# A change to a kernel

A Trainium2 kernel in Tile. Each change is traced through the code before it is run; then its result is given, and at the end why.

## The inputs

From the reference program:

~~~python
kernel_name = 'mk_flamingo_gated_d4_seqx_r4_a2a067'
~~~

The reference program's inputs, by name, type and shape:

~~~text
x: float32 [16, 128, 256]
ctx_1024: float32 [16, 128, 256]
fside_Bx1xSxS2_0: float32 [16, 1, 128, 128]
mask_BxSxS2_bk0: bool [16, 128, 128]
mask_BxS2_bk0: bool [16, 128]
g_xattn: float32 [4]
g_ffn: float32 [4]
L0_xattn_Wq: float32 [256, 256]
L0_xattn_bq: float32 [256]
L0_xattn_Wk: float32 [256, 256]
L0_xattn_bk: float32 [256]
L0_xattn_Wv: float32 [256, 256]
L0_xattn_bv: float32 [256]
L0_xattn_Wo: float32 [256, 256]
L0_xattn_bo: float32 [256]
L0_ffn_router_w: float32 [8, 256]
L0_ffn_gate_w: float32 [8, 704, 256]
L0_ffn_up_w: float32 [8, 704, 256]
L0_ffn_down_w: float32 [8, 256, 704]
L1_xattn_Wq: float32 [256, 256]
L1_xattn_bq: float32 [256]
L1_xattn_Wk: float32 [256, 256]
L1_xattn_bk: float32 [256]
L1_xattn_Wv: float32 [256, 256]
L1_xattn_bv: float32 [256]
L1_xattn_Wout: float32 [256, 256]
L1_xattn_bout: float32 [256]
L1_ffn_gate_w: float32 [8, 256]
L1_ffn_gate_bias: float32 [8]
L1_ffn_w1: float32 [8, 512, 256]
L1_ffn_w2: float32 [8, 256, 512]
L1_ffn_w3: float32 [8, 512, 256]
L1_ffn_sw1: float32 [512, 256]
L1_ffn_sw2: float32 [256, 512]
L1_ffn_sw3: float32 [512, 256]
L2_xattn_Wq: float32 [256, 256]
L2_xattn_bq: float32 [256]
L2_xattn_Wk: float32 [256, 256]
L2_xattn_bk: float32 [256]
L2_xattn_Wv: float32 [256, 256]
L2_xattn_bv: float32 [256]
L2_xattn_Wo: float32 [256, 256]
L2_xattn_bo: float32 [256]
L2_ffn_phi_w: float32 [2048, 256]
L2_ffn_phi_b: float32 [2048]
L2_ffn_expert_w: float32 [64, 256, 256]
L2_ffn_expert_b: float32 [64, 256]
L3_xattn_W_Q: float32 [256, 1024]
L3_xattn_W_K: float32 [256, 1024]
L3_xattn_W_V: float32 [256, 1024]
L3_xattn_W_O: float32 [1024, 256]
L3_ffn_Wq: float32 [256, 512]
L3_ffn_bq: float32 [512]
L3_ffn_bn_gamma: float32 [64]
L3_ffn_bn_beta: float32 [64]
L3_ffn_sub_key0: float32 [32, 32]
L3_ffn_sub_key1: float32 [32, 32]
L3_ffn_expert_down: float32 [256, 256]
L3_ffn_expert_up: float32 [256, 256]
~~~

## The kernel

This version passes the check below. Parts that the changes do not touch are left out, as marked.

~~~python
from contextlib import ExitStack
import numpy as np
import concourse.bacc as bacc
import concourse.bass as bass
import concourse.tile as tile
from concourse import mybir
from concourse._compat import with_exitstack
from concourse.bass_utils import run_bass_kernel_spmd
from concourse.masks import make_identity
F32 = mybir.dt.float32
I32 = mybir.dt.int32
BF16 = mybir.dt.bfloat16
AF = mybir.ActivationFunctionType
ALU = mybir.AluOpType
AX = mybir.AxisListType
P = 128
B, S, D = 16, 128, 256
NH = 16
NG, GT = 4, 512
ENGINES = {mybir.EngineType.PE, mybir.EngineType.Activation, mybir.EngineType.DVE, mybir.EngineType.Pool}
HUGE = 2.0 ** 100
SENT = -1.0e30
FOUND = 1.0e30
# ... lines 24 to 29 stand in the diff
    const = ctx.enter_context(tc.tile_pool(name="const", bufs=1))
    resid = ctx.enter_context(tc.tile_pool(name="resid", bufs=1))
    xtp = ctx.enter_context(tc.tile_pool(name="xtp", bufs=4))
    wp = ctx.enter_context(tc.tile_pool(name="wp", bufs=4))
    small = ctx.enter_context(tc.tile_pool(name="small", bufs=6))
    row = ctx.enter_context(tc.tile_pool(name="row", bufs=4))
    psum = ctx.enter_context(tc.tile_pool(name="psum", bufs=8, space=bass.MemoryType.PSUM))
    def bank(name):
        return psum.tile([P, 512], F32, tag="ps", name=name)
    def broadcast(ap, n):
        return ap.rearrange("(o n) -> o n", o=1).to_broadcast([P, n])
    xb = [resid.tile([P, D], F32, tag=f"x{b}", name=f"x{b}") for b in range(B)]
    def load_x(b):
        nc.sync.dma_start(out=xb[b], in_=a["x"][b])
    for b in range(2):
        load_x(b)
    gates = const.tile([P, 8], F32, name="gates")
    nc.sync.dma_start(out=gates[:, 0:4], in_=broadcast(a["g_xattn"], 4))
    nc.sync.dma_start(out=gates[:, 4:8], in_=broadcast(a["g_ffn"], 4))
    nc.scalar.activation(gates, gates, AF.Tanh)
    def gate_x(layer):
        return gates[:, layer : layer + 1]
    def gate_f(layer):
        return gates[:, 4 + layer : 5 + layer]
    ident = const.tile([P, P], F32, name="ident")
    make_identity(nc, ident)
    nhalf = const.tile([P, 1], F32, name="nhalf")
    nc.gpsimd.memset(nhalf, -0.5)
    ones = const.tile([P, P], F32, name="ones")
    nc.gpsimd.memset(ones, 1.0)
    before = const.tile([P, P], F32, name="before")
    nc.gpsimd.affine_select(
        out=before, in_=ones, compare_op=ALU.is_gt, fill=0.0, base=0, pattern=[[1, P]], channel_multiplier=-1
    )
    def counting(n, step, name):
        i = const.tile([P, n], I32, name=f"{name}i")
        nc.gpsimd.iota(i, pattern=[[step, n]], base=0, channel_multiplier=0)
        f = const.tile([P, n], F32, name=name)
        nc.vector.tensor_copy(f, i)
        return f
    count = counting(P, 1, "count")
    steps = counting(16, P, "steps")
    tiles = counting(2 * B, P, "tiles")
    parti = const.tile([P, 1], I32, name="parti")
    nc.gpsimd.iota(parti, pattern=[[0, 1]], base=0, channel_multiplier=1)
    part = const.tile([P, 1], F32, name="part")
    nc.vector.tensor_copy(part, parti)
    pari = const.tile([P, 1], I32, name="pari")
    nc.vector.tensor_scalar(pari, parti, 4, 1, ALU.arith_shift_right, ALU.bitwise_and)
    parity = const.tile([P, 2], F32, name="parity")
    nc.vector.tensor_copy(parity[:, 1:2], pari)
    nc.vector.tensor_scalar(parity[:, 0:1], parity[:, 1:2], -1.0, 1.0, ALU.mult, ALU.add)
    part1 = const.tile([P, 1], F32, name="part1")
    nc.vector.tensor_scalar(part1, part, 1.0, None, ALU.add)
    sparei = const.tile([P, NBLK1], I32, name="sparei")
    nc.gpsimd.iota(sparei, pattern=[[P, NBLK1]], base=2 * B * S + 1, channel_multiplier=1)
    spare = const.tile([P, NBLK1], F32, name="spare")
    nc.vector.tensor_copy(spare, sparei)
    normed = [tc.dram_tile([B * S, D], F32, name=f"normed{i}") for i in range(2)]
    spill = tc.dram_tile([B, P, 2048], F32, name="spill")
    results = [tc.dram_tile([(2 * B + n) * S, D], F32, name=f"results{i}") for i, n in enumerate((NBLK0, NBLK1))]
    def load_slot(src, cols, name, queue=nc.sync):
        t = wp.tile([P, WSLOT], F32, tag="w", name=name)
        queue.dma_start(out=t[:, 0:cols], in_=src)
        return t
    aw = {}
    def load_attention(layer):
        t = wp.tile([P, WSLOT], F32, tag="w", name=f"aw{layer}")
        src = a[f"aw{layer}"]
        nc.sync.dma_start(out=t[:, 0:2560], in_=src[:, 0:2560])
        nc.sync.dma_start(out=t[:, 3340:3596], in_=broadcast(a[f"bv{layer}"], D))
        tgbo = t[:, 3072:3328]
        nc.sync.dma_start(out=tgbo, in_=broadcast(a[f"bo{layer}"], D))
        wo = t[:, 2560:3072].rearrange("p (c m) -> p c m", c=2)
        bqk = t[:, 3328:3332].rearrange("p (n c) -> p n c", n=2)
        for i in range(2):
            for j in range(4):
                r = slice(64 * i + 16 * j, 64 * i + 16 * (j + 1))
                part = src[32 * j : 32 * j + 16, :]
                nc.sync.dma_start(
# ... lines 110 to 119 left out
        nc.vector.tensor_scalar(tgbo, tgbo, gate_x(layer), None, ALU.mult)
        packed = []
        for n, at in enumerate((3600, 0)):
# ... lines 123 to 129 left out
        aw[layer] = dict(
# ... lines 131 to 134 left out
    ctxp = ctx.enter_context(tc.tile_pool(name="ctxp", bufs=2))
    ctxT = {}
    def load_context(g):
        t = ctxp.tile([P, 2, GT], F32, tag="ctxT", name="ctxT")
        nc.sync.dma_start(out=t, in_=a["ctxT"][:, :, g * GT : (g + 1) * GT])
        ctxT[g] = t
# ... lines 141 to 145 left out
    def rsqrt(dst, src, eps):
        n = src.shape[-1]
        ve = small.tile([P, n], F32, tag=f"ve{n}", name="ve")
        nc.gpsimd.tensor_scalar(ve, src, eps, 1.0, ALU.add, ALU.mult)
        nc.gpsimd.tensor_tensor(dst, ve, nhalf.to_broadcast([P, n]), ALU.pow)
    def mean_rstd(src, eps=1e-5):
        st = small.tile([P, 6], F32, tag="st", name="st")
        nc.vector.bn_stats(out=st, in_=src)
# ... lines 154 to 158 left out
    def transposed(src, dst):
        pt = bank("pt")
        for c in range(2):
            nc.tensor.transpose(pt[:, c * P : (c + 1) * P], src[:, c * P : (c + 1) * P], ident)
        nc.scalar.copy(dst, pt[:, 0:256].rearrange("p (c t) -> p c t", c=2))
    class Norm:
# ... lines 165 to 169 left out
        def apply(self, b):
            mv, rs = self.known.pop(b)
            xn = self.keep[b] if self.keep is not None else row.tile([P, D], F32, tag="xn", name="xn")
            nc.vector.tensor_scalar(xn, xb[b], mv[:, 0:1], rs, ALU.subtract, ALU.mult)
            if self.store is not None:
# ... lines 175 to 195 left out
    def xattn64(layer, wqk, wvo, bias, after=()):
# ... lines 197 to 201 left out
        with ExitStack() as es:
            gp = es.enter_context(tc.tile_pool(name=f"qkv{layer}", bufs=2))
            ap = es.enter_context(tc.tile_pool(name=f"att{layer}", bufs=2))
            kTs, qTs, vs, xnTs, probs, oTs = {}, {}, {}, {}, {}, {}
            def keys(g, c):
                if c == 0:
                    if g + 1 < NG:
                        load_context(g + 1)
                    kTs[g] = wp.tile([P, WSLOT], F32, tag="w", name="kT")[:, 0:4096].rearrange("p (c t) -> p c t", c=8)
# ... lines 211 to 291 left out
            def output(b):
# ... lines 293 to 296 left out
                add_gated(b, po[:, 0:D], gate_x(layer))
# ... lines 298 to 320 left out
    def xattn16(layer, bias=None, after=None, joining=None):
        w = aw[layer]
        G = 2
        gt = G * S
        after, logits, choose = after
        with ExitStack() as es:
            gp = es.enter_context(tc.tile_pool(name=f"qkv{layer}", bufs=2))
            ap = es.enter_context(tc.tile_pool(name=f"att{layer}", bufs=2))
# ... lines 329 to 353 left out
            def value_rows(b):
# ... lines 355 to 365 left out
                if b % 4 == 3 and (b // 4 + 2 <= NG or layer < 2):
# ... lines 367 to 382 left out
            def fetch(b):
                src, picks, _ = joining
                joined[b] = []
                for i in range(picks):
                    y = gp.tile([P, D], F32, tag=f"got{i}", name=f"got{i}", bufs=4)
                    r0 = (i * B + b) * S
                    nc.sync.dma_start(out=y, in_=src[r0 : r0 + S, :])
# ... lines 390 to 398 left out
            def scores(b):
# ... lines 400 to 411 left out
                for j in range(4):
                    sc = banks[j].rearrange("p (c k) -> p c k", c=4)
                    if bias is None:
# ... lines 415 to 425 left out
            def exps(b):
# ... lines 427 to 429 left out
                for j, sc in enumerate(tiles):
                    e = sc
                    if bias is None:
# ... lines 433 to 440 left out
            def normalise(b):
                rec = sums.pop(b)
                nc.vector.reciprocal(rec, rec)
                if bias is not None:
# ... lines 445 to 448 left out
            def turn(b):
                for j, e in enumerate(probs[b]):
# ... lines 451 to 454 left out
                    if bias is None and j % 2 == 0:
# ... lines 456 to 478 left out
            def add(b):
                add_gated(b, outs.pop(b)[:, 0:D], gate_x(layer))
            added = {}
            bias_load = bias_make = None
            if bias is not None:
# ... lines 484 to 486 left out
            sign = 1.0 if bias is None else -1.0
            if joining is not None:
                for b in range(3):
                    fetch(b)
            stages = (
# ... lines 492 to 495 left out
                (0, join if joining is not None else None),
# ... lines 497 to 512 left out
            with tc.manual_schedule(engines=ENGINES):
                for t in range(-1, B + 9):
                    for lag, stage in stages:
# ... lines 516 to 520 left out
                        if stage is not None and 0 <= t - lag < B:
# ... lines 522 to 532 left out
    class Routing:
        def __init__(self, layer, pool, npicks, nblk, wr):
            self.layer, self.pool, self.nblk, self.wr = layer, pool, nblk, wr
# ... lines 536 to 554 left out
        def solve(self):
            nblk, cum = self.nblk, self.cum
            with tc.tile_pool(name=f"solve{self.layer}", bufs=1) as pool:
                self.fill(pool, nblk, cum)
        def fill(self, pool, nblk, cum):
            pn = bank("pn")
            nc.tensor.matmul(pn[:, 0:8], lhsT=ones, rhs=cum[:, B, :], start=True, stop=True)
            rank = bank("rank")
            nc.tensor.matmul(
                rank[:, 0 : B * 8], lhsT=before, rhs=self.all.rearrange("p b e -> p (b e)"), start=True, stop=False
            )
            nc.tensor.matmul(
                rank[:, 0 : B * 8], lhsT=ones, rhs=cum[:, 0:B, :].rearrange("p b e -> p (b e)"),
                start=False, stop=True,
            )
            over = pool.tile([P, 8, 16], F32, name="over")
            ends = []
            for i in range(4):
                t = pool.tile([P, 16], F32, tag=f"ends{i}", name=f"ends{i}")
                nc.gpsimd.memset(t[:, 0:8], 0.0)
                ends.append(t)
            nc.vector.tensor_tensor(
                over, pn[:, 0:8].unsqueeze(2).to_broadcast([P, 8, 16]),
                steps.unsqueeze(1).to_broadcast([P, 8, 16]), ALU.is_gt,
            )
            nc.vector.tensor_reduce(ends[0][:, 8:16], over, AX.X, ALU.add)
            for i in range(3):
                nc.vector.tensor_tensor(
                    ends[i + 1][:, 8:16], ends[i][:, 8:16], ends[i][:, 8 - (1 << i) : 16 - (1 << i)], ALU.add
                )
            end = ends[3]
            place = pool.tile([P, B, 8], F32, name="place")
            nc.vector.scalar_tensor_tensor(
                place, end[:, 7:15].unsqueeze(1).to_broadcast([P, B, 8]), float(P),
                rank[:, 0 : B * 8].rearrange("p (b e) -> p b e", e=8), ALU.mult, ALU.add,
            )
            n = len(self.masks)
            at = pool.tile([P, n, B], F32, name="at")
            for i, m in enumerate(self.masks):
                own = pool.tile([P, B, 8], F32, tag="own", name="own")
                nc.vector.tensor_tensor(own, place, m, ALU.mult)
                nc.vector.tensor_reduce(at[:, i, :], own, AX.X, ALU.add)
            ati = pool.tile([P, n * B], I32, name="ati")
            nc.vector.tensor_copy(ati, at.rearrange("p n b -> p (n b)"))
            blki = pool.tile([P, n * B], I32, name="blki")
            nc.vector.tensor_scalar(blki, ati, 7, None, ALU.arith_shift_right)
            rowi = pool.tile([P, n * B], I32, name="rowi")
            nc.vector.tensor_scalar(rowi, ati, P - 1, None, ALU.bitwise_and)
            blk = pool.tile([P, n * B], F32, name="blk")
            nc.vector.tensor_copy(blk, blki)
            row = pool.tile([P, n * B], F32, name="row")
            nc.vector.tensor_copy(row, rowi)
            inblk = pool.tile([P, n * B, nblk], F32, name="inblk")
            nc.vector.tensor_tensor(
                inblk, blk.unsqueeze(2).to_broadcast([P, n * B, nblk]),
                count[:, 0:nblk].unsqueeze(1).to_broadcast([P, n * B, nblk]), ALU.is_equal,
            )
            high = pool.tile([P, n * B, nblk], BF16, name="high")
            nc.vector.tensor_tensor(
                high, inblk, tiles[:, 0 : n * B].unsqueeze(2).to_broadcast([P, n * B, nblk]), ALU.mult
            )
            low = pool.tile([P, n * B, nblk], BF16, name="low")
            nc.vector.tensor_scalar(low, inblk, part1, None, ALU.mult)
            found = bank("found")
            for i in range(n * B):
                hot = pool.tile([P, P], BF16, tag="hot", name="hot", bufs=4)
                nc.vector.tensor_scalar(hot, count, row[:, i : i + 1], None, ALU.is_equal)
                for k, t in enumerate((high, low)):
                    nc.tensor.matmul(
                        found[:, 0:nblk], lhsT=hot, rhs=t[:, i, :],
                        start=(i == 0 and k == 0), stop=(i == n * B - 1 and k == 1),
                    )
            tok = pool.tile([P, nblk], I32, name="tok")
            nc.vector.tensor_scalar(tok, found[:, 0:nblk], -1.0, None, ALU.add)
            self.source = self.pool.tile([P, nblk], I32, name="source")
            nc.vector.tensor_scalar(self.source, tok, B * S - 1, None, ALU.bitwise_and)
            idle = pool.tile([P, nblk], F32, name="idle")
            nc.vector.scalar_tensor_tensor(idle, found[:, 0:nblk], 0.0, spare[:, 0:nblk], ALU.is_equal, ALU.mult)
            self.target = self.pool.tile([P, nblk], I32, name="target")
            nc.vector.tensor_tensor(self.target, tok, idle, ALU.add)
            past = pool.tile([P, nblk, 8], F32, name="past")
            nc.vector.tensor_tensor(
                past, end[:, 8:16].unsqueeze(1).to_broadcast([P, nblk, 8]),
                count[:, 0:nblk].unsqueeze(2).to_broadcast([P, nblk, 8]), ALU.is_le,
            )
            expert = pool.tile([P, nblk], F32, name="expert")
            nc.vector.tensor_reduce(expert, past, AX.X, ALU.add)
# ... lines 642 to 648 stand in the diff
        table = src.rearrange("e p c -> (e p) c")
        cuts = [(i0, min(256, inter - i0)) for i0 in range(0, inter, 256)]
        with ExitStack() as es:
            mp = es.enter_context(tc.tile_pool(name=f"moe{layer}", bufs=2))
            weights, tokens, hidden, hiddenT = {}, {}, {}, {}
            def fetch(out, of, rows, j):
                nc.gpsimd.indirect_dma_start(
                    out=out, out_offset=None, in_=of,
                    in_offset=bass.IndirectOffsetOnAxis(ap=rows[:, j : j + 1], axis=0),
                )
            def load(j):
                w = wp.tile([P, WSLOT], F32, tag="w", name=f"we{layer}")
                fetch(w[:, 0:width], table, routing.rows, j)
                xr = mp.tile([P, D], F32, tag="xr", name="xr", bufs=3)
                fetch(xr, normed[layer], routing.source, j)
                weights[j], tokens[j] = w, xr
            def turn_tokens(j):
                xT = mp.tile([P, 2, P], F32, tag="xT", name="xT")
                transposed(tokens[j], xT)
                tokens[j] = xT
            def gate_up(j, cut):
                i0, m = cut
                wgu = weights[j][:, 0 : 4 * inter].rearrange("p (g c i) -> p c g i", g=2, c=2)
                if i0 == 0:
                    hidden[j] = mp.tile([P, inter], F32, tag="h", name="h")
                pg = bank("pg")
                for k in range(2):
                    nc.tensor.matmul(
                        pg[:, 0 : 2 * m].rearrange("p (g i) -> p g i", g=2), lhsT=tokens[j][:, k, :],
                        rhs=wgu[:, k, :, i0 : i0 + m], start=(k == 0), stop=(k == 1),
                    )
                sg = mp.tile([P, 256], F32, tag="sg", name="sg", bufs=3)
                nc.scalar.activation(sg[:, 0:m], pg[:, 0:m], AF.Silu)
                nc.vector.tensor_tensor(hidden[j][:, i0 : i0 + m], sg[:, 0:m], pg[:, m : 2 * m], ALU.mult)
            def turn_hidden(j):
                h = hidden.pop(j)
                hT = mp.tile([P, nic, P], F32, tag="hT", name="hT")
                for c0 in range(0, nic, 4):
                    pt = bank("pt")
                    n = min(4, nic - c0)
                    for c in range(n):
                        m = min(P, inter - (c0 + c) * P)
                        nc.tensor.transpose(
                            pt[0:m, c * P : (c + 1) * P], h[:, (c0 + c) * P : (c0 + c) * P + m], ident
                        )
                    full = min(n, inter // P - c0)
                    nc.scalar.copy(hT[:, c0 : c0 + full, :], pt[:, 0 : full * P].rearrange("p (c t) -> p c t", c=full))
                    if full < n:
                        nc.vector.tensor_copy(hT[0:m, c0 + full, :], pt[0:m, full * P : n * P])
                hiddenT[j] = hT
            def down(j):
                wd = weights.pop(j)[:, 4 * inter : width].rearrange("p (c d) -> p c d", c=nic)
                hT = hiddenT.pop(j)
                pd = bank("pd")
                for ic in range(nic):
                    m = min(P, inter - ic * P)
                    nc.tensor.matmul(
                        pd[:, 0:D], lhsT=hT[0:m, ic, :], rhs=wd[0:m, ic, :], start=(ic == 0), stop=(ic == nic - 1)
                    )
                y = mp.tile([P, D], F32, tag="y", name="y", bufs=3)
                nc.vector.tensor_copy(y, pd[:, 0:D])
                i = nc.gpsimd.indirect_dma_start(
                    out=results[layer], in_=y, in_offset=None,
                    out_offset=bass.IndirectOffsetOnAxis(ap=routing.target[:, j : j + 1], axis=0),
# ... lines 713 to 734 stand in the diff
        wd = t[:, 4 * inter : 4 * inter + nic * D].rearrange("p (c d) -> p c d", c=nic)
        with tc.tile_pool(name="shared", bufs=2) as mp:
            hTs = {}
            def gate_up(g):
                hTs[g] = mp.tile([P, nic, GT], F32, tag="hT", name="hT")
                for ic in range(nic):
                    ps = [bank("pg"), bank("pu")]
                    for i in range(2):
                        for k in range(2):
                            nc.tensor.matmul(
                                ps[i], lhsT=wgu[:, i, k, ic * P : (ic + 1) * P], rhs=xnT[g][:, k, :],
                                start=(k == 0), stop=(k == 1),
                            )
                    sg = mp.tile([P, GT], F32, tag="sg", name="sg", bufs=3)
                    nc.scalar.activation(sg, ps[0], AF.Silu)
                    nc.vector.tensor_tensor(hTs[g][:, ic, :], sg, ps[1], ALU.mult)
            def down(g):
                hT = hTs.pop(g)
                for i in range(4):
                    pd = bank("pd")
                    for ic in range(nic):
                        nc.tensor.matmul(
                            pd[:, 0:D], lhsT=hT[:, ic, i * S : (i + 1) * S], rhs=wd[:, ic, :],
                            start=(ic == 0), stop=(ic == nic - 1),
                        )
                    add_gated(4 * g + i, pd[:, 0:D], gate)
            pipeline(NG, gate_up, down)
    def attention_ffn0():
        with tc.tile_pool(name="r0", bufs=1) as rp:
            wr = rp.tile([P, 2, 8], F32, name="wr0")
            nc.sync.dma_start(out=wr, in_=a["rw0"])
            routing = Routing(0, rp, 1, NBLK0, wr)
            vals = [rp.tile([P, 16], F32, tag=f"lg{i}", name=f"lg{i}") for i in range(2)]
            for t in vals:
                nc.gpsimd.memset(t, SENT)
            turned = {}
            def into(b):
                turned[b] = rp.tile([P, 2, P], F32, tag="rT", name="rT", bufs=2)
                return turned[b]
            def logits(b):
                nc.vector.tensor_copy(vals[b % 2][:, 0:8], routing.logits(b, turned.pop(b)))
            def choose(b):
# ... lines 777 to 783 stand in the diff
            wr = rp.tile([P, 2, 8], F32, name="wr1")
            nc.sync.dma_start(out=wr, in_=a["rw1"])
            gb = rp.tile([P, 8], F32, name="gb1")
            nc.sync.dma_start(out=gb, in_=broadcast(a["gb1"], 8))
            routing = Routing(1, rp, 2, NBLK1, wr)
            vals = [rp.tile([P, 16], F32, tag=f"lg{i}", name=f"lg{i}") for i in range(2)]
            for t in vals:
                nc.gpsimd.memset(t, SENT)
            weights = [const.tile([P, B], F32, tag=f"wt{i}", name=f"wt{i}") for i in range(2)]
            xnT = {}
            into = in_groups(xnT, 4, lambda: xtp.tile([P, 2, GT], F32, tag="xnT", name="xnT"))
            known = {}
            def logits(b):
                pr = routing.logits(b, xnT[b // 4][:, :, b % 4 * S : (b % 4 + 1) * S])
                red = small.tile([P, 1], F32, tag="red1", name="red")
                nc.vector.tensor_reduce(red, pr, AX.X, ALU.max, negate=True)
                lg = small.tile([P, 8], F32, tag="lg1", name="lg")
                tot = small.tile([P, 1], F32, tag="tot1", name="tot")
                nc.scalar.activation(lg, pr, AF.Exp, bias=red, accum_out=tot)
                known[b] = lg, tot
            def choose(b):
                lg, tot = known.pop(b)
                nc.vector.reciprocal(tot, tot)
                nc.vector.scalar_tensor_tensor(vals[b % 2][:, 0:8], lg, tot, gb, ALU.mult, ALU.add)
                nc.vector.tensor_tensor(tot, tot, gate_f(1), ALU.mult)
                routing.choose(b, vals[b % 2])
                for t, m in zip(weights, routing.masks):
                    own = small.tile([P, 8], F32, tag="own1", name="own")
                    nc.vector.scalar_tensor_tensor(own, lg, tot, m[:, b, :], ALU.mult, ALU.mult)
                    nc.vector.tensor_reduce(t[:, b : b + 1], own, AX.X, ALU.add)
            attention1((Norm(into, store=normed[1]), logits, choose), joining)
            ws = load_slot(a["we1"][8], 3072, "ws")
# ... lines 816 to 822 stand in the diff
            kept = es.enter_context(ExitStack())
            kp = kept.enter_context(tc.tile_pool(name="keep", bufs=1))
            keep = [kp.tile([P, D], F32, tag=f"k{b}", name=f"k{b}") for b in range(B)]
            norm, xnT = norm_stage(keep)
            attention2((norm, None, None), joining)
            yp = es.enter_context(tc.tile_pool(name="soft", bufs=1))
            pb = yp.tile([P, 2048], F32, name="phib")
            nc.sync.dma_start(out=pb, in_=broadcast(a["phib"], 2048))
            phi = load_slot(a["phi"], 4096, "phi")[:, 0:4096].rearrange("p (c n) -> p c n", c=2)
            yt = [yp.tile([P, 2, D], F32, tag=f"yt{c}", name=f"yt{c}") for c in range(8)]
            top = yp.tile([P, B, 2, 32], F32, name="top")
            xtT, ews, ebs, xs, xsT = {}, {}, {}, {}, {}
            def load_experts(n):
                ews[n] = load_slot(a["ew2"][n], 4096, f"ew{n}")[:, 0:4096].rearrange("p (e c d) -> p e c d", e=8, c=2)
            def slots_norm(n, dp):
                for m in range(0 if n == 0 else n + 2, min(8, n + 3)):
                    load_experts(m)
                ebs[n] = dp.tile([P, 2, D], F32, tag="eb", name="eb", bufs=2)
                for i in range(2):
                    e0 = 8 * n + 4 * i
                    nc.sync.dma_start(
                        out=ebs[n][:, i, :], in_=a["eb2"][e0 : e0 + 4].unsqueeze(1).to_broadcast([4, 32, D])
                    )
                pt = bank("pt")
                for i in range(2):
                    c = n % 4 * 2 + i
                    for k in range(2):
                        nc.tensor.transpose(
                            pt[:, i * D + k * P : i * D + (k + 1) * P], xtT[n // 4][:, k, c * P : (c + 1) * P], ident
                        )
                t = dp.tile([P, 2, D], F32, tag="xs", name="xs", bufs=2)
                nc.vector.tensor_scalar(t, pt.rearrange("p (i d) -> p i d", i=2), -33000.0, 65000.0, ALU.max, ALU.min)
                mv = small.tile([P, 2, 2], F32, tag="mv2", name="mv2")
                for i in range(2):
                    st = small.tile([P, 6], F32, tag="st", name="st")
                    nc.vector.bn_stats(out=st, in_=t[:, i, :])
                    nc.vector.bn_aggr(out=mv[:, i, :], in_=st)
                rs = small.tile([P, 2], F32, tag="rs2", name="rs2")
                rsqrt(rs, mv[:, :, 1], 1e-5)
                nm = small.tile([P, 2], F32, tag="nm2", name="nm2")
                nc.vector.scalar_tensor_tensor(nm, mv[:, :, 0], -1.0, rs, ALU.mult, ALU.mult)
                for i in range(2):
                    nc.scalar.activation(t[:, i, :], t[:, i, :], AF.Tanh, bias=nm[:, i : i + 1], scale=rs[:, i : i + 1])
                xs[n] = t
            def slots_turn(n, dp):
                x = xs.pop(n)
                pt = bank("pt")
                for i in range(2):
                    for k in range(2):
                        c = 2 * i + k
                        nc.tensor.transpose(pt[:, c * P : (c + 1) * P], x[:, i, k * P : (k + 1) * P], ident)
                t = dp.tile([P, 4, P], F32, tag="xsT", name="xsT", bufs=2)
                nc.scalar.copy(t, pt.rearrange("p (c t) -> p c t", c=4))
                xsT[n] = t
            def slots_expert(n, dp):
                t = xsT.pop(n)
                py = bank("py")
                for i in range(2):
                    for k in range(2):
                        for j in range(4):
                            nc.tensor.matmul(
                                py[32 * j : 32 * (j + 1), i * D : (i + 1) * D],
                                lhsT=t[:, 2 * i + k, 32 * j : 32 * (j + 1)],
                                rhs=ews[n][:, 4 * i + j, k, :], start=(k == 0), stop=(k == 1),
                            )
                nc.vector.tensor_tensor(yt[n], py.rearrange("p (i d) -> p i d", i=2), ebs.pop(n), ALU.add)
            slots = (slots_norm, slots_turn, slots_expert)
            cws = {}
            def fetch(n):
                cw = wp.tile([P, WSLOT], F32, tag="w", name="cw")[:, 0:4096].rearrange("p (i m) -> p i m", i=2)
                nc.sync.dma_start(out=cw, in_=spill[2 * n : 2 * n + 2].rearrange("i p m -> p i m"))
                for i in range(2):
                    cws[2 * n + i] = cw[:, i, :]
            with ExitStack() as es2:
                dp = es2.enter_context(tc.tile_pool(name="disp", bufs=3))
                acc, ds = {}, {}
                def dispatch(u):
                    hf, b = divmod(u, B)
                    lg = dp.tile([P, 1024], F32, tag="lg", name="lg", bufs=2)
                    tok = slice((b % 4) * S, (b % 4 + 1) * S)
# ... lines 903 to 950 left out
            with tc.tile_pool(name="comb", bufs=3) as cp:
# ... lines 952 to 1000 left out
    def attention_ffn3():
        norm, xnT = norm_stage()
        attention3(after=[norm.whole])
        with ExitStack() as es:
# ... lines 1005 to 1072 left out
            def head_mean(dst, src):
                s = kp.tile([P, 1], F32, tag="hs", name="hs")
                nc.vector.tensor_reduce(s, src, AX.X, ALU.add)
# ... lines 1076 to 1098 left out
                both = ctxp.tile([P, 2, 4, S], F32, tag="ctxT", name="both")
# ... lines 1100 to 1151 left out
            def mix(b):
                pr, rest = picked.pop(b)
                we = bank("we")
                for h in range(8):
                    nc.tensor.matmul(
                        we[:, 0:D], lhsT=ident, rhs=pr[:, h].rearrange("p i k -> p (i k)"), start=(h == 0), stop=(h == 7)
                    )
                    if h == 0:
                        nc.tensor.matmul(we[:, D - 1 : D], lhsT=ident, rhs=rest, start=False, stop=False)
                ew = pp.tile([P, D], F32, tag="ew", name="ew")
                nc.vector.tensor_tensor(ew, eh[b], we[:, 0:D], ALU.mult)
# ... lines 1163 to 1180 left out
    def attention1(after, joining):
        load_attention(1)
        with tc.tile_pool(name="rel", bufs=3) as rp:
            loaded = {}
            def load(b):
                m = rp.tile([P, S], a["mask"].dtype, tag="m", name="m")
                nc.sync.dma_start(out=m, in_=a["mask"][b])
                r = rp.tile([P, S], F32, tag="r", name="r")
                nc.sync.dma_start(out=r, in_=a["rel"][b])
                loaded[b] = m, r
# ... lines 1191 to 1199 left out
            xattn16(1, (load, make), after, joining)
    def attention3(after):
        wa = load_slot(a["wqk3"], 4096, "wqk3", nc.gpsimd)
        wb = load_slot(a["wvo3"], 4096, "wvo3", nc.gpsimd)
        with tc.tile_pool(name="kpm", bufs=1) as rp:
# ... lines 1205 to 1212 left out
        xattn16(0, after=after)
    def attention2(after, joining):
        load_attention(2)
        xattn16(2, after=after, joining=joining)
# ... lines 1217 to 1233 left out
def _experts(gate, up, down):
    inter = gate.shape[1]
    nic = -(-inter // P)
    d = np.zeros((down.shape[0], nic * P, down.shape[1]), down.dtype)
    d[:, :inter] = down.swapaxes(1, 2)
    return np.concatenate([_rows(gate.swapaxes(1, 2), 2), _rows(up.swapaxes(1, 2), 2), _rows(d, nic)], axis=-1)
def layout(i):
# ... lines 1241 to 1243 left out
    shared = [np.concatenate([i[f"L1_ffn_{w}"], i[f"L1_ffn_s{w}"][None]]) for w in ("w1", "w3", "w2")]
    arrays = dict(
# ... lines 1246 to 1248 left out
        ctxT=i["ctx_1024"].reshape(B * S, 2, P).transpose(2, 1, 0),
# ... lines 1250 to 1256 left out
        we0=_experts(i["L0_ffn_gate_w"], i["L0_ffn_up_w"], i["L0_ffn_down_w"]),
# ... lines 1258 to 1262 left out
        we1=_experts(*shared),
# ... lines 1264 to 1297 left out
~~~

## The check

Each version is built for the chip and then run in the instruction-level simulator with its race detector on. The run must end, and the outputs must be finite and agree with the reference within bounds. A version can fail by a data race, a semaphore race, a deadlock, NaN or inf, wrong values, a read of memory that it has not written, or a refusal by the build. The simulator fills memory that was never written with NaN and refuses most reads of bytes that still belong to an earlier tile. Tile gives a tile its slot at its first write; tiles of one tag take their slots in the order in which the code first writes them, while other ready work may be reordered; a deadlock over slots is found when the kernel is built. The race detector takes semaphore waits and drains, with what follows from them, as order. Queue order serves between TensorE's matmuls and transposes, except in the row-tile case below; on another engine it does not order a compute instruction's write after an earlier compute instruction's read, whatever the distance. It also counts as data races, when nothing orders them, two engines on one PSUM bank and 32-partition quadrant, reads included; two matmuls from different row tiles of one tiling mode into one bank and quadrant; and two Pool instructions in which different Q7 cores both read or both write the same 16 partitions, the cores being counted from each operand's start partition. A wait on an engine's compute instruction covers its earlier compute instructions. Most reads of SBUF or PSUM bytes last written under another tensor's name are refused, padding included.

## Change 1, to the kernel above

~~~diff
--- before.py
+++ after.py
@@ -24,6 +24,8 @@
 WSLOT = 4352
 NBLK0 = B * S // P + 7
 NBLK1 = 2 * B * S // P + 7
+FEW0 = B * S // P + 4
+FEW1 = 2 * B * S // P + 4
 @with_exitstack
 def flamingo_gated(ctx: ExitStack, tc: tile.TileContext, a, out):
     nc = tc.nc
@@ -642,7 +644,9 @@
             nc.vector.tensor_scalar(expert, expert, 7.0, float(P), ALU.min, ALU.mult)
             self.rows = self.pool.tile([P, nblk], I32, name="rows")
             nc.vector.tensor_scalar(self.rows, expert, part, None, ALU.add)
-    def sorted_experts(routing, src, inter, lead=None):
+            self.used = self.pool.tile([P, 1], I32, name="used")
+            nc.vector.tensor_copy(self.used, end[:, 15:16])
+    def sorted_experts(routing, src, inter, few, lead=None):
         layer, nblk = routing.layer, routing.nblk
         nic = (inter + P - 1) // P
         width = 4 * inter + nic * D
@@ -713,22 +717,32 @@
                 )
                 tc.declare_no_dep(i.ins, group=f"results{layer}", reason="each row of results is written once")
                 tc.add_to_no_dep_group(f"results{layer}", i.ins)
-            for t in range(-3, nblk + 1):
-                if 0 <= t + 3 < nblk:
-                    load(t + 3)
-                if t == -1 and lead is not None:
-                    lead()
-                if 0 <= t < nblk:
-                    gate_up(t, cuts[0])
-                if 0 <= t - 1 < nblk:
-                    turn_hidden(t - 1)
-                if 0 <= t + 1 < nblk:
-                    turn_tokens(t + 1)
-                if 0 <= t < nblk:
-                    for cut in cuts[1:]:
-                        gate_up(t, cut)
-                if 0 <= t - 1 < nblk:
-                    down(t - 1)
+            def blocks(first, last):
+                for t in range(first - 1, last + 1):
+                    if first + 3 <= t + 3 < last:
+                        load(t + 3)
+                    if first <= t < last:
+                        gate_up(t, cuts[0])
+                    if first <= t - 1 < last:
+                        turn_hidden(t - 1)
+                    if first <= t + 1 < last:
+                        turn_tokens(t + 1)
+                    if first <= t < last:
+                        for cut in cuts[1:]:
+                            gate_up(t, cut)
+                    if first <= t - 1 < last:
+                        down(t - 1)
+            for j in range(2):
+                load(j)
+            if lead is not None:
+                lead()
+            used = nc.values_load(routing.used[0:1, 0:1], min_val=1, max_val=nblk, skip_runtime_bounds_check_because="x")
+            with tc.If(used > few):
+                for j in range(few, nblk):
+                    load(j)
+                blocks(few, nblk)
+            load(2)
+            blocks(0, few)
     def shared_expert(t, inter, xnT, gate):
         nic = inter // P
         wgu = t[:, 0 : 4 * inter].rearrange("p (g c i) -> p g c i", g=2, c=2)
@@ -777,7 +791,7 @@
                 routing.choose(b, vals[b % 2])
             attention0((Norm(into, store=normed[0]), logits, choose))
             routing.solve()
-            sorted_experts(routing, a["we0"], 704)
+            sorted_experts(routing, a["we0"], 704, FEW0)
         return results[0], 1, lambda i, b: gate_f(0)
     def attention_ffn1(joining):
         with tc.tile_pool(name="r1", bufs=1) as rp:
@@ -816,7 +830,7 @@
             routing.solve()
             def shared():
                 shared_expert(ws, 512, xnT, gate_f(1))
-            sorted_experts(routing, a["we1"][0:8], 512, shared)
+            sorted_experts(routing, a["we1"][0:8], 512, FEW1, shared)
         return results[1], 2, lambda i, b: weights[i][:, b : b + 1]
     def attention_ffn2(joining):
         with ExitStack() as es:
~~~

### Trace

1. The diff, hunk by hunk.
- Constants: `FEW0` = 16+4 = 20 and `FEW1` = 32+4 = 36, beside `NBLK0` = 23 and `NBLK1` = 39.
- `fill`: a new `[P, 1]` I32 tile `used` in `self.pool`, copied on VectorE from `end[:, 15:16]`; `sorted_experts` gains `few`.
- Loop: it becomes `blocks(first, last)`. The order is `load(0)`, `load(1)`, `lead()`, `values_load`, a `tc.If` with three loads and three blocks, `load(2)`, `blocks(0, few)`. Tags touched: `w` (pool `wp`, 4 slots), `xr` (3), `xT`, `h`, `hT` (2 each), `sg`, `y` (3 each), `ps` (8).
- Both call sites pass `FEW0` or `FEW1`.

2. Is `used` written from defined bytes? `end = ends[3]`, and its columns 8:16 come from the third `tensor_tensor` of the prefix sum. Column 15 is the inclusive sum over 8 experts of blocks per expert. The copy stands inside `fill`, so the `solve` pool is still open. `used` lives in `self.pool`, which is `rp` and outlives `sorted_experts`. The F32 to I32 copy has the form of `tensor_copy(ati, ...)`: SBUF to SBUF, whole numbers below 2^24. `routing.solve()` precedes the `values_load` at both call sites.

3. Do the bounds `min_val=1, max_val=nblk` hold? In layer 0, 2048 tokens over 8 experts give a sum of ceilings from 16 to 16+7 = 23. In layer 1, 4096 picks give 32 to 39. `steps` has 16 thresholds, which cover 2048 tokens for one expert. Both ranges lie inside the declared bounds.

4. Is skipping blocks `few..nblk-1` sound in value? With `used <= few`, every picked `place` is below `128*used`, so `found` is 0 in those columns and `target` is -1 + `spare`, never below row 4096. The printed `fetch(b)` reads rows `(i*B+b)*S` onward, at most (16+15)*128+127 = 4095. The skipped blocks would write only rows that this read never reaches.

5. `blocks(0, few)` by hand, layer 0.
- t=-1: load needs 3 <= 2, false; `turn_tokens(0)`.
- t=0: `load(3)`, `gate_up(0)`, `turn_tokens(1)`.
- t=10: `load(13)`, `gate_up(10)`, `turn_hidden(9)`, `turn_tokens(11)`, `down(9)`.
- t=16: `load(19)`, the last load.
- t=20: `turn_hidden(19)`, `down(19)`.

Blocks 0, 1, 2 are loaded outside, so 0 to 19 are covered once each. In the body, `blocks(20, 23)` needs 23 <= t+3 < 23 for a load, which never holds. The three explicit loads supply 20, 21, 22. The indices are complete.

6. Tag `xr`, 3 slots, layer 0. First writes in code order: xr0, xr1, then xr20, xr21, xr22 in the body.
- xr0 is written by `fetch(xr, normed[layer], routing.source, j)` in `load(0)` and takes slot A. xr1 takes slot B.
- The only reader of an `xr` tile is `transposed(tokens[j], xT)` in `turn_tokens(j)`. For j=0 and j=1 that call is in `blocks(0, few)`, at t=-1 and t=0, after the `If`.
- An `If` body is scheduled as one unit and is not interleaved with instructions outside it. So slots A and B are either held through the whole body, or freed by outside work that runs before it.
- If held, one slot C rotates. xr20 takes C and `turn_tokens(20)` frees it. `turn_tokens(21)` needs xr21 and an `xT` slot; xT20 holds one of two, so the second is free. xr22 follows `turn_tokens(21)`.

The data chain alone is acyclic on one slot. The Pool queue is the open point: the loads are written before the scatters, and reordering of ready work covers that.

7. Tag `w`, 4 slots, layer 0. `load(0)` and `load(1)` take two slots. Their last reader is `weights.pop(j)[:, 4 * inter : width]` in `down(j)`, after the `If` in code. Two slots remain for w20, w21, w22.
- w20 and w21 take them, provided no older tile of the tag is live. The attention weights were last read before `routing.solve()` as far as printed.
- w22 waits for `down(20)`.
- `down(20)` needs hT20, from `turn_hidden(20)`, from `gate_up(20)`, from xT20 and w20. By data, none of these needs w22 or xr22.
- In code order the gather of w22 stands on Pool ahead of the gather of xr22 and the scatter of y20. The slot of w20 is freed by the matmuls of `down(20)` on TensorE, not by that scatter.

No cycle appears here even with Pool in code order.

8. Step 6 again with every queue in code order. Pool: w20, xr20, w21, xr21, w22, xr22, scatters. TensorE: `turn_tokens(20)` at t=19; at t=20 `gate_up(20, cut0)`, `turn_tokens(21)`, the other cuts; at t=21 `gate_up(21, cut0)`, `turn_hidden(20)`, `turn_tokens(22)`, the other cuts, `down(20)`.
- `turn_tokens(22)` needs xr22, which stands behind w22 on Pool, and w22 needs `down(20)`, which stands behind `turn_tokens(22)` on TensorE. In strict code order this is a cycle, so the closing line of step 7 is too strong.
- xr22 and w22 have different tags, and `sorted_experts` prints no `manual_schedule`. The scheduler may issue xr22 before w22. Reordering of ready work breaks the cycle for layer 0.

9. Tag `w`, layer 1. `ws = load_slot(a["we1"][8], 3072, "ws")` takes one slot. `load(0)` and `load(1)` take two more. `lead()` runs `shared_expert`, the last reader of `ws`, before the `If`, so that slot is free again. The body has two slots for w36, w37, w38, the count of step 7. The chain is w36, `down(36)`, w38, and it resolves by the same reordering. Cuts are 2 here (512/256) against 3 in layer 0; `h` and `hT` hold two slots each and no tile of those tags is written before the `If` in code.

10. After the `If`. `load(2)` writes the tags after w22 and xr22 in code order, so it follows the body. Its slots are those released by `down(21)`, `down(22)` and `turn_tokens(22)`. When the branch is skipped those releases never execute. The slots were last read before the `If` by older tiles, and the waits for `load(2)` must be valid on both paths. The Trainium skill does not say how releases cross a conditional block; Tile generates these semaphores and no printed line overrides them.

11. Scatters to `results`. The body's scatters join the group `results{layer}` through `add_to_no_dep_group`. Their `target` columns 20 to 22 name tokens or spare rows distinct from those of columns 0 to 19: `spare` is 4097 + 128*j + p, largest row 4096+128*22+127 = 7039, inside (32+23)*128 = 7040 rows. The later `fetch(b)` reads depend on all writers as tracked accesses. The unwritten spare rows stay unread, per step 4.

12. Weighing. No fault is certain. The possible ones rank as follows: a slot deadlock at build from the cycle in step 8, if ready work inside the `If` is not reordered; a refusal of `values_load` or of slots shared across the `If`; an ordering gap on the skipped path. The riskiest new access is the gather of w22 into the slot of w20. It is closed by `weights.pop(j)` in `down(20)`, which reads nothing from block 22. The forecast is a pass, with deadlock the nearest alternative.

Verdict before the run: it passes the check (chance of passing: 57 in 100).

### Result

The version deadlocked.

~~~text
DeadlockException: Deadlock detected!
Tile ctxT_4642 (needed by I-4643, InstDMACopy from kernel.py::141) is waiting for a slot of tag 'ctxT' (without tag= or offset=, a tile's tag is its name) of pool 'ctxp' (bufs=2); all of that tag's slots are held by ctxT_1788, ctxT_2326.
Tile we0_2805 (needed by I-2804, BassTileConditionalBlock from kernel.py::740) is waiting for a slot of tag 'w' of pool 'wp' (bufs=4); only 2 of that tag's slots are held (by we0_2781, we0_2789), but this control-flow block can't start until as many are free as its body uses.
If the tiles on a line above must be live at the same time, raise bufs= for their tag or give some of them another tag.
  line 1308, in kernel: with tile.TileContext(nc) as tc:
~~~

## Trying a fix

The second message line names the fault: the conditional block, whose first `w` tile is we0_2805, needs as many free slots as its body uses. The body loads blocks 20, 21 and 22, so it uses three `w` tiles. Of the 4 slots, we0_2781 and we0_2789, from `for j in range(2): load(j)`, hold two until `down(0)` and `down(1)`, which follow the block. Three wanted, two free. Tag `xr` has the same slip: three wanted of 3, two held until `turn_tokens`. Layer 1 repeats both. The ctxT line is likely a consequence, its holders awaiting later attention. The early loop set this off. A repair can let the block enter with three slots of each tag free; loading blocks 0 to 2 after it does so for both tags without more SBUF.

~~~diff
--- before.py
+++ after.py
@@ -733,6 +733,4 @@
                     if first <= t - 1 < last:
                         down(t - 1)
-            for j in range(2):
-                load(j)
             if lead is not None:
                 lead()
@@ -742,5 +740,6 @@
                     load(j)
                 blocks(few, nblk)
-            load(2)
+            for j in range(3):
+                load(j)
             blocks(0, few)
     def shared_expert(t, inter, xnT, gate):
~~~

No tile of `w` or `xr` made by `sorted_experts` is live when the block starts, and `lead()` has already read `ws`. The body's three tiles fit 4 and 3 slots, so it never waits inside for a later release. Afterwards blocks 0 to 2 load before `blocks(0, few)`, which loads 3 onward as before. No space is added. The remaining risk is what the deadlock hid: `values_load`, scatters in a no-dependency group inside the block, and releases on the skipped path. Chance of passing: 72 in 100.

The patched version passed the check.

The run confirms that the block can start once three slots of `w` and `xr` are free. It does not show whether `xr` alone would have stopped the build. The patch cures the fault and still skips blocks `few` onward. It gives up the gathers of blocks 0 and 1 ahead of `lead()` and the `If`. Speed was not timed, and the patched version was not run on a chip.

## Why change 1 failed

The deciding rule comes from the message: a block waits at its start for the slots that its whole body uses, and does not recycle them inside while short. The original loop had no conditional block, so each gather waited for one slot only, and the tile that held it was released by a `down` (for `xr`, by a `turn_tokens`) that could still be issued.

The count needed is not printed. In the patched version the body still creates three `xT` tiles on two slots and passes, so the need is likely capped at `bufs`. No program was built for the failing version.

On a chip. The build stops while the instructions are being ordered, so no program exists and nothing reaches a chip.

The trace in hindsight. Step 7 had the numbers: "Two slots remain for w20, w21, w22", then "w22 waits for `down(20)`". It assumed without checking that a block starts with fewer free slots than its body uses and recycles them inside. Step 6 had already called the body one unit, which was the cue to compare the counts at its entry. Steps 6 ("one slot C rotates") and 9 made the same assumption.

Step 6's alternative, "freed by outside work that runs before it", is false: `turn_tokens(0)` writes tag `ps` after the body's tiles in code order.

Step 8 found a code-order cycle and closed it on assumed reordering. It is not the reported fault. The patched version lacks it, since block 22's weights find a third free slot and need not wait for `down(20)`.

Step 10's "last read before the `If` by older tiles" is false for tag `xr`: pool `mp` is new, so on the skipped path no earlier tile of that tag has used its third slot.

To carry over. When a change wraps tile allocations in `tc.If`, count for each tag the slots held by tiles whose last reader comes after the block, and compare `bufs` minus that number with the tiles of that tag created in the body. Where slots are held across the block, as here by tiles that its body does not use, and fewer are free than the body creates, expect a slot deadlock at build.
